# A change to a kernel

A Trainium2 kernel in raw Bass. Each change is traced through the code before it is run; then its result is given, and at the end why.

## The inputs

From the reference program:

~~~python
kernel_name = 'mk_flamingo_gated_d1_seqx_r8_3f3221'
~~~

The reference program's inputs, by name, type and shape:

~~~text
x: float32 [8, 256, 256]
ctx_2048: float32 [8, 1601, 256]
g_xattn: float32 [1]
g_ffn: float32 [1]
L0_xattn_ln_w: float32 [256]
L0_xattn_ln_b: float32 [256]
L0_xattn_wq: float32 [2048, 256]
L0_xattn_wq_scale: float32 []
L0_xattn_q_in_scale: float32 [256]
L0_xattn_wqx: float32 [2048, 256]
L0_xattn_wqx_scale: float32 []
L0_xattn_qx_in_scale: float32 [256]
L0_xattn_wk: float32 [1024, 256]
L0_xattn_wk_scale: float32 []
L0_xattn_k_in_scale: float32 [256]
L0_xattn_wv: float32 [1024, 256]
L0_xattn_wv_scale: float32 []
L0_xattn_v_in_scale: float32 [256]
L0_xattn_w_kv_x: float32 [2048, 256]
L0_xattn_qln_w: float32 [128]
L0_xattn_qln_b: float32 [128]
L0_xattn_kln_w: float32 [128]
L0_xattn_kln_b: float32 [128]
L0_xattn_qxln_w: float32 [128]
L0_xattn_qxln_b: float32 [128]
L0_xattn_kxln_w: float32 [128]
L0_xattn_kxln_b: float32 [128]
L0_xattn_wproj: float32 [256, 4096]
L0_xattn_proj_w_scale: float32 []
L0_xattn_proj_in_scale: float32 []
L0_xattn_proj_smooth: float32 [4096]
L0_ffn_router_w: float32 [8, 256]
L0_ffn_gate_up_proj: float32 [8, 256, 1024]
L0_ffn_down_proj: float32 [8, 512, 256]
L0_ffn_shared_gate_w: float32 [256, 512]
L0_ffn_shared_up_w: float32 [256, 512]
L0_ffn_shared_down_w: float32 [512, 256]
~~~

## The kernel

This version passes the check below. Parts that the changes do not touch are left out, as marked.

~~~python
from contextlib import ExitStack
import concourse.bass as bass
from concourse import mybir
ALU = mybir.AluOpType
ACT = mybir.ActivationFunctionType
AX_X = mybir.AxisListType.X
AX_XY = mybir.AxisListType.XY
F32 = mybir.dt.float32
F16 = mybir.dt.float16
BF16 = mybir.dt.bfloat16
U16 = mybir.dt.uint16
I32 = mybir.dt.int32
P = 128
B, S, H = 8, 256, 256
SC = 1601
G, HPG, D = 8, 2, 128
CK = H // P
ST = S // P
# ... lines 19 to 27 left out
E, I = 8, 512
FC = I // P
LEAD = 2
RING = 3
STEP_JOBS = {0: ["SP0", "KV0"], 1: ["SP1", "KV1"], 2: ["KV2", "KV3"], 3: ["KV4", "KV5"], 4: ["KV6", "OT"], 5: ["ST0"],
             6: ["ST1", "KT0"], 7: ["MS0"], 8: ["MS1", "KT1"], 9: ["MX0", "MX1"], 10: ["NS", "MX2", "MX3"],
# ... lines 34 to 37 left out
ROW_JOBS = G * (PREP_JOBS + 1) + 4
# ... lines 39 to 54 left out
class Jobs:
    def __init__(self, half, const):
        self.half, self.const = half, const
    def slot(self):
        return self.const % 2
    def released_before(self):
        return self.half + self.const // 2
    def ready(self):
        return self.half * 2 + (self.const + 1)
    def back(self, n):
        return Jobs(self.half, self.const - n)
    def step(self):
        self.const += 1
def plan(engine, fori):
    every = PREP_JOBS + 1
    engine.body(-1, G - 1, Jobs(0, 0), attend=False, phase_a=True, new_row=True, ot=False)
    at = PREP_JOBS + 2
    engine.body(0, 0, Jobs(0, at), ot=False)
    at += PREP_JOBS
    def rest(b, last):
        half = b * (ROW_JOBS // 2)
        engine.body(b, 1, Jobs(half, at))
        with fori(0, 2) as i:
            engine.body(b, i * 2 + 2, Jobs(half + i * every, at + every), parity=0, pair=i + 1)
            engine.body(b, i * 2 + 3, Jobs(half + i * every, at + 2 * every), parity=1, pair=i + 1)
        engine.body(b, 6, Jobs(half, at + 5 * every), phase_a=not last)
        engine.body(b, 7, Jobs(half, at + 6 * every + (0 if last else 2)), prep=not last, new_row=not last)
        return half, at + 7 * every + (0 if last else 2)
    with fori(0, B - 1) as b:
        half, n = rest(b, False)
        engine.body(b + 1, 0, Jobs(half, n), pj=True)
    half, n = rest(B - 1, True)
    engine.tail(B - 1, Jobs(half, n - PREP_JOBS))
NEWTON = 3
RSQRT_STEPS = 1 + 3 * NEWTON
def rsqrt(nc, out, v, t, wait):
    yield wait(nc.vector.tensor_scalar(out.bitcast(I32), v.bitcast(I32), -0.5, float(0x5F3759DF), ALU.mult, ALU.add))
    for _ in range(NEWTON):
# ... lines 93 to 96 left out
def moments(nc, stats, n, mean, rstd, tmp, eps, wait):
    me, mo, ve, vo = (stats[:, :, i] for i in (1, 4, 2, 5))
    nc.vector.tensor_tensor(tmp[0], me, mo, ALU.add)
    nc.vector.tensor_tensor(tmp[1], me, mo, ALU.subtract)
# ... lines 101 to 106 left out
def attention_block(nc, a, x1_dram, inv_smooth, slots):
    with ExitStack() as ctx:
        def sb(name, shape, dt):
            return ctx.enter_context(nc.sbuf_tensor(name, shape, dt))
        def sem(name):
            return ctx.enter_context(nc.semaphore(name))
# ... lines 113 to 154 left out
        with nc.sbuf_tensor("w_stage", [P, 4, WC], F32) as w_stage, \
                nc.sbuf_tensor("w_mean", [P, 2, G], F32) as w_mean, nc.sbuf_tensor("scale_in", [P, 4, H], F32) as scale_in, \
                nc.sbuf_tensor("smooth_in", [P, 2, G * 4 * D // P], F32) as smooth_in, nc.Block() as block:
            @block.sync
            def _(sp):
# ... lines 160 to 173 left out
            @block.scalar
            def _(act):
                seen = 0
                for n, (src, hi, lo) in enumerate(loads):
# ... lines 178 to 181 left out
                    nc.scalar.activation(hi, w_stage[:, n % 4, :], ACT.Copy).then_inc(w_hi, 1)
                act.wait_ge(small_loaded, 64)
                nc.scalar.activation(col("coef"), col("gate"), ACT.Tanh).then_inc(coef_step, 1)
            @block.vector
            def _(dve):
# ... lines 187 to 189 left out
                for n, (src, hi, lo) in enumerate(loads):
# ... lines 191 to 193 left out
                    else:
# ... lines 195 to 200 left out
                        nc.vector.tensor_tensor(k_cols, k_cols, w_mean[:, 1, :].unsqueeze(2).to_broadcast([P, G, D]), ALU.subtract)\
                            .then_inc(w_centered, 1)
                        dve.wait_ge(w_hi, seen_hi)
                        nc.vector.tensor_tensor(lo, w_stage[:, n % 4, :], hi, ALU.subtract).then_inc(w_part, 1)
# ... lines 205 to 217 left out
            @block.gpsimd
            def _(pool):
# ... lines 220 to 334 left out
        def order(steps, attend, phase_a):
            if attend or not phase_a:
                return steps
            return [sum(ROUND_JOBS.values(), [])] + [[n for n in names if n[:2] != "XA"] for names in steps]
        class PE(Body):
            def __init__(self, pe):
                self.pe, self.seen = pe, {}
            def start(self, jobs):
                if not (isinstance(jobs.half, int) and jobs.released_before() == 0):
                    self.pe.wait_ge(slot_free[jobs.slot()], jobs.released_before())
                return work[:, jobs.slot(), :]
            def job(self, name, jobs):
# ... lines 347 to 356 left out
                elif kind == "SP":
                    if j == 0 and self.new_row:
                        pe.wait_ge(*self.seen["XA1"])
                    for lo_col, n, t in ((0, 2 * D, 0), (2 * D, D, 1), (3 * D, D, 2), (4 * D, 2 * D, 3)):
                        for i in range(2 * CK):
                            src = (xq_hi, xq_lo)[i % 2]
                            last = nc.tensor.matmul(w[:, lo_col:lo_col + n], src[:, t, i // 2, j * P:(j + 1) * P],
                                                    w_self[:, i // 2, bass.ds(self.wg * GW + lo_col, n)],
                                                    start=(i == 0), stop=(i == 2 * CK - 1))
                elif kind == "KV":
                    pe.wait_ge(ctx_split, (self.row + 1) * CK)
                    t0, n = KV_TILES[j]
                    for t in range(t0, t0 + n):
                        r = rows_of(t)
                        o = w[0:r, (t - t0) * 2 * D:(t - t0 + 1) * 2 * D]
                        for i in range(3 * CK):
                            c, part = i // 3, i % 3
                            last = nc.tensor.matmul(o, (ctx_hi, ctx_hi, ctx_lo)[part][:, c, t * P:t * P + r],
                                                    (wkv_hi, wkv_lo, wkv_hi)[part][:, c, bass.ds(self.wg * 2 * D, 2 * D)],
                                                    start=(i == 0), stop=(i == 3 * CK - 1))
                elif kind == "ST":
# ... lines 378 to 380 left out
                elif kind == "KT":
# ... lines 382 to 386 left out
                elif kind == "MX":
# ... lines 388 to 393 left out
                elif kind == "MS":
# ... lines 395 to 399 left out
                elif kind in ("NS", "NC"):
# ... lines 401 to 405 left out
                elif kind == "OT":
# ... lines 407 to 410 left out
                elif kind == "PJ":
# ... lines 412 to 490 left out
        class ACTE(Body):
            def __init__(self, act):
                self.act = act
            def job(self, name, jobs):
# ... lines 495 to 500 left out
                if kind == "XA":
                    wb = w[:, 0:512].bitcast(BF16).rearrange("p (n s) -> p n s", s=S)
                    for i in range(4):
                        n = j * 4 + i
                        last = nc.scalar.activation(xq_hi[:, n // CK, n % CK, :], wb[:, i, :], ACT.Copy, scale=col("in_scale", n))
                    last.then_inc(xq_hi_done, 1)
                elif kind == "SP":
                    nc.scalar.activation(raw_self[:, j, :], w[:, 0:GW], ACT.Copy).then_inc(raw_self_done, 1)
                    nc.scalar.activation(v_hi[:, pp, j, 0:D], w[:, 3 * D:4 * D], ACT.Copy, scale=col("wv_s"))\
                        .then_inc(vself_hi_done, 1)
                elif kind == "KV":
# ... lines 512 to 514 left out
                    nc.scalar.activation(raw_k[0:r, t0:t0 + n, :], o[:, :, 0:D], ACT.Copy)
                    nc.scalar.activation(v_hi[0:r, pp, ST + t0:ST + t0 + n, 0:D], o[:, :, D:2 * D], ACT.Copy).then_inc(kv_evac, 1)
# ... lines 517 to 522 left out
                elif kind == "ST":
# ... lines 524 to 530 left out
                elif kind == "KT":
# ... lines 532 to 537 left out
                elif kind in ("NS", "NC"):
                    at = Q if kind == "NC" else 0
                    nc.scalar.activation(neg_max[:, pp, at:at + Q], w[0:1, 0:Q], ACT.Copy).then_inc(free, 1)
                elif kind == "OT":
                    self.out_turned(w, free)
                jobs.step()
            def split_ctx(self, c):
                self.act.wait_ge(ctx_loaded, self.b * (16 * CK) + 16 * (CK + c + 1))
                nc.scalar.activation(ctx_hi[:, c, :], ctx_in[:], ACT.Copy).then_inc(ctx_hi_done, 1)
            def out_turned(self, w, free):
                g = self.cat_g
                nc.scalar.activation(catT[:, bass.ds(g * 4, 4), :].rearrange("p c s -> p (c s)"), w.bitcast(BF16)[:, 0:1024],
                                     ACT.Copy).then_inc(free, 1)
# ... lines 551 to 588 left out
        class DVE(Body):
# ... lines 590 to 596 left out
            def norm_tokens(self):
# ... lines 598 to 604 left out
                for rnd in range(2):
# ... lines 606 to 608 left out
                    for i, _ in enumerate(moments(nc, x_stats[:], H, x_mean[:], x_rstd[:], [x_tmp[:, i] for i in range(4)],
# ... lines 610 to 612 left out
                    for st in range(ST):
                        last = nc.vector.tensor_scalar(xt[:, st, :], xt[:, st, :], x_mean[:, st:st + 1], x_rstd[:, st:st + 1],
                                                       ALU.subtract, ALU.mult)
# ... lines 616 to 636 left out
            def job(self, name, jobs):
# ... lines 638 to 641 left out
                if kind == "XA":
                    wb = w[:, 0:512].bitcast(BF16).rearrange("p (n s) -> p n s", s=S)
                    dve.wait_ge(xq_hi_done, (self.b + 1) * 2 + (j + 1))
                    for i in range(4):
                        n = j * 4 + i
                        last = nc.vector.scalar_tensor_tensor(
                            out=xq_lo[:, n // CK, n % CK, :], in0=wb[:, i, :], scalar=col("in_scale", n),
                            in1=xq_hi[:, n // CK, n % CK, :], op0=ALU.mult, op1=ALU.subtract)
                    last.then_inc(free, 1)
                elif kind == "SP":
                    dve.wait_ge(vself_hi_done, self.pr * ST + j + 1)
                    nc.vector.scalar_tensor_tensor(out=v_lo[:, pp, j, :], in0=w[:, 3 * D:4 * D], scalar=col("wv_s"),
                                                   in1=v_hi[:, pp, j, 0:D], op0=ALU.mult, op1=ALU.subtract).then_inc(free, 1)
                    for i, c in enumerate((0, 1, 2, 4, 5)):
                        last = nc.vector.bn_stats(stats[:, j * 5 + i, :], raw_self[:, j, c * P:(c + 1) * P])
                elif kind == "KV":
# ... lines 658 to 661 left out
                    nc.vector.tensor_tensor(v_lo[0:r, pp, ST + t0:ST + t0 + n, :], o[:, :, D:2 * D],
                                            v_hi[0:r, pp, ST + t0:ST + t0 + n, 0:D], ALU.subtract).then_inc(free, 1)
                    for t in range(t0, t0 + n):
                        last = nc.vector.bn_stats(stats[0:r, 10 + t, :], raw_k[0:r, t, :])
                    if j == len(KV_TILES) - 1:
                        for _ in self.norms(last, 1):
# ... lines 668 to 670 left out
                    if j in NORM_JOBS:
                        for _ in range(8):
                            next(self.chain, None)
                elif kind == "ST":
# ... lines 675 to 678 left out
                    nc.vector.tensor_tensor(selfT_lo[:, pp, :, tokens], selfT_f[:, :, tokens], selfT_hi[:, pp, :, tokens],
                                            ALU.subtract).then_inc(selfT_lo_done, 1)
                elif kind == "KT":
# ... lines 682 to 685 left out
                    if j == 1:
                        dve.wait_ge(kxT_hi_done, self.pr * 2 + 2)
                        nc.vector.tensor_tensor(kxT_lo[:, pp, c0:c0 + n], kxT_f[:, c0:c0 + n], kxT_hi[:, pp, c0:c0 + n],
                                                ALU.subtract).then_inc(kxT_lo_done, 1)
                elif kind == "MX":
# ... lines 691 to 695 left out
                elif kind == "MS":
# ... lines 697 to 702 left out
                elif kind == "PJ":
# ... lines 704 to 709 left out
            def norms(self, last, half):
                lo, hi = ((0, 10 + KT_TILES[0][1]), (10 + KT_TILES[0][1], 10 + CT))[half]
                dve, base = self.dve, self.pr * STAT_STEPS + half * (STAT_STEPS // 2)
# ... lines 713 to 722 left out
            def norm_self(self, last):
# ... lines 724 to 726 left out
                for i, c in enumerate((0, 1, 2, 4, 5)):
                    o = raw_self[:, 0, c * P:(c + 1) * P]
                    ins = nc.vector.tensor_scalar(o, o, mean[:, i:i + 1], rstd[:, i:i + 1], ALU.subtract, ALU.mult)
# ... lines 730 to 737 left out
            def low(self, k, ahead=0):
                r = P if k < ST else rows_of(k - ST)
                self.dve.wait_ge(exp_done, (self.pr if ahead else self.at) * NT + (k + 1 + EXP_CREDIT))
                nc.vector.tensor_tensor(p_lo[0:r, k % RING, :], p_f[0:r, k % RING, :], p_hi[0:r, k % RING, :], ALU.subtract)\
# ... lines 742 to 765 left out
            def split_ctx(self, c):
                self.dve.wait_ge(ctx_hi_done, self.b * CK + (CK + c + 1))
                nc.vector.tensor_tensor(ctx_lo[:, c, :], ctx_in[:], ctx_hi[:, c, :], ALU.subtract).then_inc(ctx_split, 1)
            def body(self, b, g, jobs, attend=True, prep=True, ot=True, phase_a=False, new_row=False, pj=False, parity=None, pair=None):
# ... lines 770 to 774 left out
                if not attend:
                    for _ in tokens:
# ... lines 777 to 815 left out
        class Pool(Body):
# ... lines 817 to 821 left out
            def round_difference(self, dst, n, summed, done):
                self.pool.wait_ge(summed, n + 1)
                nc.gpsimd.tensor_tensor(dst, q_sum[:], q_mag[:], ALU.subtract).then_inc(done, 1)
# ... lines 825 to 830 left out
            def body(self, b, g, jobs, attend=True, prep=True, ot=True, phase_a=False, new_row=False, pj=False, parity=None, pair=None):
# ... lines 832 to 837 left out
                for k, names in enumerate(steps):
                    if attend and k % 2 == 0 and k + 1 < NT:
# ... lines 840 to 842 left out
                        nc.gpsimd.tensor_tensor(p_lo[0:r, m % RING, :], p_f[0:r, m % RING, :], p_hi[0:r, m % RING, :],
                                                ALU.subtract).then_inc(plo_pool, 1)
                    if prep and k in NORM_TILES:
                        t0, t1 = NORM_TILES[k][0], sum(NORM_TILES[k])
                        half = int(t0 > 0)
                        pool.wait_ge(stat_step, self.pr * STAT_STEPS + (half + 1) * (STAT_STEPS // 2))
# ... lines 849 to 859 left out
                    for name in names:
                        if name == "KT0":
# ... lines 862 to 865 left out
                            nc.gpsimd.tensor_tensor(kxT_lo[:, self.pp, c0:c0 + n], kxT_f[:, c0:c0 + n],
                                                    kxT_hi[:, self.pp, c0:c0 + n], ALU.subtract).then_inc(kxT_lo_done, 1)
# ... lines 868 to 872 left out
        class SP(Body):
            def __init__(self, sp):
                self.sp = sp
            def load_chunk(self, row, c):
                self.sp.dma_start(ctx_in[:], a["ctxT"][bass.ds(row, 1), c * P:(c + 1) * P, :].rearrange("a p n -> p (a n)"))\
                    .then_inc(ctx_loaded, 16)
            def load_tokens(self, row, to, done):
                self.sp.dma_start(to[:], a["x"][bass.ds(row, 1)].rearrange("a (t p) n -> p (a t) n", p=P)).then_inc(done, 16)
            def body(self, b, g, jobs, attend=True, prep=True, ot=True, phase_a=False, new_row=False, pj=False, parity=None, pair=None):
# ... lines 882 to 897 left out
                if prep:
# ... lines 899 to 901 left out
                    sp.dma_start(smooth[:, self.pp, :], inv_smooth[bass.ds(gp, 1), :].partition_broadcast(P).rearrange("p a n -> p (a n)"))\
                        .then_inc(smooth_loaded[self.pp], 16)
                if pj:
                    names = sum(body_jobs(attend, prep, ot, phase_a, pj), [])
                    self.residual(b - 1, Jobs(jobs.half, jobs.const + names.index("PJ1")))
            def residual(self, row, pj1):
# ... lines 908 to 911 left out
                sp.dma_start(x1_dram[bass.ds(row, 1)].rearrange("a (t p) n -> p (a t) n", p=P), x_res[:]).then_inc(x1_stored, 16)
            def tail(self, b, jobs):
                self.residual(b, Jobs(jobs.half, jobs.const + 2))
        with nc.Block() as block:
            @block.sync
            def _(sp):
# ... lines 918 to 923 left out
            @block.tensor
            def _(pe):
                pe.wait_ge(init_done, 2)
                plan(PE(pe), pe.Fori)
            @block.scalar
            def _(act):
                act.wait_ge(init_done, 2)
                plan(ACTE(act), act.Fori)
            @block.vector
            def _(dve):
# ... lines 934 to 943 left out
            @block.gpsimd
            def _(pool):
                plan(Pool(pool), pool.Fori)
TG = 4
NG = B * ST // TG
TOK = TG * P
TT = B * ST
U = E + 1
NB = TT + E - 1
# ... lines 953 to 955 left out
SHARED_FIRST = 3
STEPS = [("shared", r, c) for r in range(SHARED_FIRST) for c in range(FC)] + [("block", j, 0) for j in range(NB)]\
    + [("shared", r, c) for r in range(SHARED_FIRST, NG) for c in range(FC)]
NS = len(STEPS)
def experts_block(nc, a, x1, x_slots, y_slots, out):
    with ExitStack() as ctx:
        def sb(name, shape, dt):
            return ctx.enter_context(nc.sbuf_tensor(name, shape, dt))
        def sem(name):
            return ctx.enter_context(nc.semaphore(name))
        ident = sb("e_ident", [P, P], F32)
        before = sb("e_before", [P, P], BF16)
        every = sb("e_every", [P, P], BF16)
        gu_hi = sb("gu_hi", [P, CK, U * 2 * I], F16)
        gu_lo = sb("gu_lo", [P, CK, U * 2 * I], F16)
        dn_hi = sb("dn_hi", [P, FC, U * H], F16)
        dn_lo = sb("dn_lo", [P, FC, U * H], F16)
# ... lines 973 to 986 left out
        bT_hi = sb("e_bT_hi", [P, 2, CK, P], F16)
        bT_lo = sb("e_bT_lo", [P, 2, CK, P], F16)
        yb = sb("e_yb", [P, 2, H], F32)
        silu = sb("e_silu", [P, 2, TOK], F32)
        h_f = sb("e_h_f", [P, 2, TOK], F32)
        h_hi = sb("e_h_hi", [P, 2, TOK], F16)
        h_lo = sb("e_h_lo", [P, 2, TOK], F16)
# ... lines 994 to 1017 left out
        gu = ctx.enter_context(nc.psum_tensor("gu", [P, 2, 2, TOK], F32))
# ... lines 1019 to 1027 left out
        router_hi_done = sem("e_router_hi")
        router_done = sem("e_router_done")
        gate_done = sem("e_gate_done")
        x_loaded = [sem(f"e_x{r}_loaded") for r in range(NG)]
        norm_step = sem("e_norm_step")
        normed = sem("e_normed")
        turned = sem("e_turned")
        xT_hi_done = sem("e_xT_hi_done")
        xT_done = sem("e_xT_done")
        logits_done = sem("e_logits_done")
        route_step = sem("e_route_step")
        sig_done = sem("e_sig_done")
        hot_done = sem("e_hot_done")
        ranked = sem("e_ranked")
        expert_done = sem("e_expert_done")
        slot_done = sem("e_slot_done")
        xr_done = sem("e_xr_done")
        scattered = sem("e_scattered")
        xb_loaded = [sem(f"e_xb{i}_loaded") for i in range(3)]
        b_turned = sem("e_b_turned")
        bT_hi_done = sem("e_bT_hi_done")
        bT_done = sem("e_bT_done")
        gu_done = sem("e_gu_done")
        silu_done = sem("e_silu_done")
# ... lines 1052 to 1057 stand in the diff
        yb_stored = [sem("e_yb0_stored"), sem("e_yb1_stored")]
        gathered = [sem(f"e_gathered{r}") for r in range(NG)]
        y_added = sem("e_y_added")
        stored = sem("e_stored")
        NORM_STEPS = 1 + MOMENT_STEPS + 1
        DVE_PARTS = tuple(n for n in range(WP, PARTS) if n % 3 == 0)
        def lo_before(n):
            dve = sum(1 for m in DVE_PARTS if m < n)
            return n - dve, dve
        def staged(n):
            s = stage[:, n % STAGE, :]
            return s if n % WP < CK else s.rearrange("p (c n) -> p c n", c=FC)
        def part(n):
            u, i = n // WP, n % WP
# ... lines 1072 to 1077 stand in the diff
            if dve:
                engine.wait_ge(w_lo_dve, dve)
        with nc.Block() as block:
            @block.sync
            def _(sp):
                def load_part(n):
                    u, i = n // WP, n % WP
                    if n >= STAGE:
                        wait_parts(sp, n - STAGE + 1)
                    if i < CK:
                        src = a["w_gu"][u, i * P:(i + 1) * P, :]
                    else:
                        src = a["w_dn"][u].rearrange("(c p) n -> p c n", p=P)
                    sp.dma_start(staged(n), src).then_inc(w_loaded[n % STAGE], 16)
                for r in range(NG):
                    sp.dma_start(xs[:, r * TG:(r + 1) * TG], x1[r * (TG // ST):(r + 1) * (TG // ST)]
                                 .rearrange("b (t p) n -> p (b t) n", p=P)).then_inc(x_loaded[r], 16)
                    if r == 0:
                        for n in range(WP):
                            load_part(n)
                        sp.dma_start(router[:], a["router"].rearrange("(c p) e -> p c e", p=P)).then_inc(small_loaded, 16)
                        sp.dma_start(gate[:, 0:1], a["g_ffn"].partition_broadcast(P)).then_inc(small_loaded, 16)
                for n in range(WP, PARTS):
                    load_part(n)
# ... lines 1102 to 1114 left out
                for r in range(NG):
                    if r < SHARED_FIRST:
                        sp.wait_ge(y_added, r + 1)
                    else:
                        sp.wait_ge(group_taken, r + 1)
                    sp.dma_start(out[r * (TG // ST):(r + 1) * (TG // ST)].rearrange("b (t p) n -> p (b t) n", p=P),
                                 xs[:, r * TG:(r + 1) * TG]).then_inc(stored, 16)
                sp.wait_ge(stored, 16 * NG)
            @block.tensor
            def _(pe):
                def turn_group(r):
                    pe.wait_ge(normed, r + 1)
                    if r >= 1:
                        pe.wait_ge(xT_done, r)
                    for t in range(TG):
                        for k in range(CK):
                            last = nc.tensor.transpose(turn[:, k, t * P:(t + 1) * P], xn[:, r * TG + t, k * P:(k + 1) * P], ident[:])
                    last.then_inc(turned, 1)
                def turn_block(j):
                    pe.wait_ge(xb_loaded[j % 3], 16 * (j // 3 + 1))
                    if j >= 2:
                        pe.wait_ge(bT_done, j - 1)
                    for k in range(CK):
                        last = nc.tensor.transpose(turn[:, j % 2, k * P:(k + 1) * P], xb[:, j % 3, k * P:(k + 1) * P], ident[:])
# ... lines 1139 to 1146 stand in the diff
                        if s == 0:
                            pe.wait_ge(w_lo_pool, CK)
                        for half in range(2):
                            for i in range(3 * CK):
                                k, p = i // 3, i % 3
                                o = half * I + c * P
                                last = nc.tensor.matmul(gu[:, s % 2, half, :], (gu_hi, gu_lo, gu_hi)[p][:, k, o:o + P],
                                                        (xT_hi, xT_hi, xT_lo)[p][:, k, n * TOK:(n + 1) * TOK],
                                                        start=(i == 0), stop=(i == 3 * CK - 1))
                    else:
                        if n == 0:
                            wait_parts(pe, PARTS)
# ... lines 1159 to 1175 stand in the diff
                                pe.wait_ge(w_lo_pool, WP)
                            elif n < SHARED_FIRST:
                                pe.wait_ge(group_taken, n)
                            else:
                                pe.wait_ge(group_taken, n)
                                pe.wait_ge(y_taken, NB)
                        for t in range(TG):
                            for i in range(3):
                                last = nc.tensor.matmul(acc[:, t, :], (h_hi, h_hi, h_lo)[i][:, s % 2, t * P:(t + 1) * P],
                                                        (dn_hi, dn_lo, dn_hi)[i][:, c, 0:H],
                                                        start=(c == 0 and i == 0 and t % 2 == 0),
                                                        stop=(c == FC - 1 and i == 2), skip_group_check=True)
                    else:
                        if n < 2:
                            pe.wait_ge(group_taken, SHARED_FIRST)
                        else:
                            pe.wait_ge(y_taken, n - 1)
                        e = self_expert[n]
                        for m in range(FC):
                            for i in range(3):
                                last = nc.tensor.matmul(acc[:, (n % 2) * 2, :], (h_hi, h_hi, h_lo)[i][:, s % 2, m * P:(m + 1) * P],
                                                        (dn_hi, dn_lo, dn_hi)[i][:, m, bass.ds(e * H, H)],
                                                        start=(m == 0 and i == 0), stop=(m == FC - 1 and i == 2))
                    last.then_inc(down_done, 1)
                def logits():
                    pe.wait_ge(xT_done, NG)
# ... lines 1202 to 1211 left out
                    flat = hot[:].rearrange("p t e -> p (t e)")
                    nc.tensor.matmul(turn[:, 1, 0:TT * E], before[:], flat, start=True, stop=False, skip_group_check=True)
                    for t in range(TT - 1):
                        o = turn[:, 1, (t + 1) * E:TT * E].rearrange("p (t e) -> p t e", e=E)
                        nc.tensor.matmul(o, every[:], hot[:, t:t + 1, :].to_broadcast([P, TT - 1 - t, E]),
                                         start=False, stop=(t == TT - 2), skip_group_check=True)
                    nc.tensor.matmul(turn[:, 1, TT * E:2 * TT * E], every[:], flat, start=False, stop=True, skip_group_check=True)\
                        .then_inc(ranked, 1)
                self_expert = {}
                def load_expert(j):
                    if j == 0:
                        pe.wait_ge(expert_done, 1)
                    self_expert[j] = pe.value_load(expert[0:1, j:j + 1], min_val=0, max_val=E)
                pe.wait_ge(tables_made, 1)
                turn_group(0)
                gate_up(0)
                turn_group(1)
                gate_up(1)
                turn_group(2)
                for s in range(NS):
                    if s == 1:
                        turn_group(3)
                    if s == 2:
                        logits()
# ... lines 1236 to 1241 stand in the diff
                            if STEPS[ahead][1] == 0:
                                turn_block(0)
# ... lines 1244 to 1250 stand in the diff
                    act.wait_ge(w_loaded[n % STAGE], 16 * (n // STAGE + 1))
                    nc.scalar.activation(part(n)[0], staged(n), ACT.Copy).then_inc(w_hi, 1)
                def turned_hi(r):
                    act.wait_ge(turned, r + 1)
                    nc.scalar.activation(xT_hi[:, :, r * TOK:(r + 1) * TOK], turn[:], ACT.Copy).then_inc(xT_hi_done, 1)
                def block_hi(j):
                    act.wait_ge(b_turned, j + 1)
                    nc.scalar.activation(bT_hi[:, j % 2], turn[:, j % 2, 0:CK * P].rearrange("p (k n) -> p k n", k=CK), ACT.Copy)\
                        .then_inc(bT_hi_done, 1)
                def gate_silu(s):
                    act.wait_ge(gu_done, s + 1)
                    if s >= 2:
# ... lines 1263 to 1272 stand in the diff
                    if j >= 2:
                        act.wait_ge(yb_stored[j % 2], 16 * (j // 2))
                    nc.scalar.activation(yb[:, j % 2, :], acc[:, (j % 2) * 2, :], ACT.Copy, scale=gate[:, 1:2]).then_inc(y_taken, 1)
                for n in range(WP):
                    split_hi(n)
                act.wait_ge(small_loaded, 32)
                nc.scalar.activation(router_hi[:], router[:], ACT.Copy).then_inc(router_hi_done, 1)
                nc.scalar.activation(gate[:, 1:2], gate[:, 0:1], ACT.Tanh).then_inc(gate_done, 1)
                turned_hi(0)
                n = WP
                for s in range(NS):
                    if s < 3:
                        turned_hi(s + 1)
                    gate_silu(s)
                    if s == 3:
                        act.wait_ge(logits_done, 1)
                        act.wait_ge(route_step, 1)
                        nc.scalar.activation(sig[:], top[:], ACT.Tanh, scale=0.5).then_inc(sig_done, 1)
                    for _ in range(3):
                        if n < PARTS and s >= 1:
                            split_hi(n)
                            n += 1
                    kind, j, c = STEPS[s]
                    ahead = s + 2
                    if ahead < NS and STEPS[ahead][0] == "block" and STEPS[ahead][1] == 0:
                        block_hi(0)
# ... lines 1299 to 1308 stand in the diff
                    dve.wait_ge(w_hi, n + 1)
                    hi, lo = part(n)
                    nc.vector.tensor_tensor(lo, staged(n), hi, ALU.subtract).then_inc(w_lo_dve, 1)
                n_norm = [0]
                def norm_wait(ins):
                    n_norm[0] += 1
                    ins.then_inc(norm_step, 1)
                    dve.wait_ge(norm_step, n_norm[0])
                def norm(r):
                    t0, t1 = r * TG, (r + 1) * TG
                    dve.wait_ge(x_loaded[r], 16)
                    for t in range(t0, t1):
                        last = nc.vector.bn_stats(stats[:, t, :], xs[:, t, :])
                    norm_wait(last)
                    for _ in moments(nc, stats[:, t0:t1], H, mean[:, t0:t1], rstd[:, t0:t1], [tmp[:, i, t0:t1] for i in range(4)],
                                     eps[:, t0:t1], norm_wait):
                        pass
                    for t in range(t0, t1):
                        last = nc.vector.tensor_scalar(xn[:, t, :], xs[:, t, :], mean[:, t:t + 1], rstd[:, t:t + 1],
                                                       ALU.subtract, ALU.mult)
                    last.then_inc(normed, 1)
                def turned_lo(r):
                    dve.wait_ge(xT_hi_done, r + 1)
                    nc.vector.tensor_tensor(xT_lo[:, :, r * TOK:(r + 1) * TOK], turn[:], xT_hi[:, :, r * TOK:(r + 1) * TOK],
                                            ALU.subtract).then_inc(xT_done, 1)
                def block_lo(j):
                    dve.wait_ge(bT_hi_done, j + 1)
                    nc.vector.tensor_tensor(bT_lo[:, j % 2], turn[:, j % 2, 0:CK * P].rearrange("p (k n) -> p k n", k=CK),
                                            bT_hi[:, j % 2], ALU.subtract).then_inc(bT_done, 1)
# ... lines 1338 to 1345 stand in the diff
                        dve.wait_ge(gate_done, 1)
                    if r == NG - 1:
                        dve.wait_ge(y_added, NG)
                    x = xs[:, r * TG:(r + 1) * TG]
                    ins = nc.vector.scalar_tensor_tensor(out=x, in0=acc[:], scalar=gate[:, 1:2], in1=x, op0=ALU.mult, op1=ALU.add)
                    ins.then_inc(group_taken, 1)
                def add_routed(r):
                    dve.wait_ge(gathered[r], 16 * TG)
                    if r < SHARED_FIRST:
                        dve.wait_ge(group_taken, r + 1)
                    x = xs[:, r * TG:(r + 1) * TG]
                    nc.vector.tensor_tensor(x, x, xn[:, r * TG:(r + 1) * TG], ALU.add).then_inc(y_added, 1)
                m = [0]
                def route(ins):
                    m[0] += 1
                    ins.then_inc(route_step, 1)
                    dve.wait_ge(route_step, m[0])
                over_e = [P, TT, E]
                def choose():
                    lg = turn[:, 0, 0:TT * E].rearrange("p (t e) -> p t e", e=E)
                    dve.wait_ge(logits_done, 1)
                    route(nc.vector.tensor_reduce(top[:], lg, AX_X, ALU.max))
                    route(nc.vector.tensor_tensor(cand[:], lg, top[:].unsqueeze(2).to_broadcast(over_e), ALU.is_equal))
                    dve.wait_ge(tables_made, 1)
# ... lines 1370 to 1378 left out
                def assign():
# ... lines 1380 to 1387 left out
                    route(nc.vector.tensor_tensor(begin[:], end[:], used[:], ALU.subtract))
# ... lines 1389 to 1394 left out
                    route(nc.vector.tensor_tensor(past[:], end[0:1].unsqueeze(1).to_broadcast([1, NB, E]), number[:], ALU.is_le))
                    route(nc.vector.tensor_reduce(expert_f[:], past[:], AX_X, ALU.add))
                    nc.vector.tensor_scalar(expert[:], expert_f[:], float(E - 1), 1.0, ALU.min, ALU.add).then_inc(expert_done, 1)
                norm_wait(nc.vector.memset(eps[:], EPS))
                norm(0)
                norm(1)
                turned_lo(0)
                norm(2)
                dve.wait_ge(router_hi_done, 1)
                nc.vector.tensor_tensor(router_lo[:], router[:], router_hi[:], ALU.subtract).then_inc(router_done, 1)
                parts = list(DVE_PARTS)
                for s in range(NS):
                    if s < 3:
                        if s == 1:
                            norm(3)
                        turned_lo(s + 1)
                    hidden(s)
                    if s == 3:
                        choose()
                        scaled(0, 4)
                    if s == 4:
                        scaled(4, 10)
                    if s == 5:
                        scaled(10, TT)
                        assign()
                    if s >= 2 and parts:
                        split_lo(parts.pop(0))
                    ahead = s + 2
                    if ahead < NS and STEPS[ahead][0] == "block" and STEPS[ahead][1] == 0:
                        assert not parts
# ... lines 1425 to 1430 stand in the diff
                        add_routed(STEPS[s][2])
                take_group(NG - 1, NS - 1)
            @block.gpsimd
            def _(pool):
                def split_lo(n):
                    pool.wait_ge(w_hi, n + 1)
                    hi, lo = part(n)
                    nc.gpsimd.tensor_tensor(lo, staged(n), hi, ALU.subtract).then_inc(w_lo_pool, 1)
                def hidden_lo(s):
                    pool.wait_ge(h_hi_done, s + 1)
                    nc.gpsimd.tensor_tensor(h_lo[:, s % 2, :], h_f[:, s % 2, :], h_hi[:, s % 2, :], ALU.subtract).then_inc(h_split, 1)
                nc.gpsimd.memset(ident[:], 0.0).then_inc(table_step, 1)
                nc.gpsimd.memset(before[:], 1.0).then_inc(table_step, 1)
                nc.gpsimd.memset(every[:], 1.0)
                nc.gpsimd.memset(upto[:], 0.0).then_inc(table_step, 1)
                for e in range(E):
                    nc.gpsimd.memset(order[:, :, e:e + 1], float(e - E))
                for t in range(TT):
                    nc.gpsimd.memset(fill[:, :, t:t + 1], float(t * P))
                for j in range(NB):
                    nc.gpsimd.memset(number[:, j, :], float(j))
                pool.wait_ge(table_step, 3)
                for e in range(E):
                    nc.gpsimd.memset(upto[:, e, 0:e + 1], 1.0)
                nc.gpsimd.affine_select(out=before[:], in_=before[:], compare_op=ALU.is_gt, fill=0.0, base=0,
                                        pattern=[[1, P]], channel_multiplier=-1)
                nc.gpsimd.affine_select(out=ident[:], in_=ident[:], compare_op=ALU.not_equal, fill=1.0, base=0,
                                        pattern=[[-1, P]], channel_multiplier=1).then_inc(tables_made, 1)
                parts = [n for n in range(PARTS) if n not in DVE_PARTS]
# ... lines 1460 to 1466 stand in the diff
                    if s == 6:
                        pool.wait_ge(slot_done, 1)
                        for t in range(TT):
                            pool.wait_ge(xr_done, t + 1)
                            nc.gpsimd.indirect_dma_start(out=x_slots, out_offset=bass.IndirectOffsetOnAxis(ap=slot[:, t:t + 1], axis=0),
                                                         in_=xn[:, t, :], in_offset=None).then_inc(scattered, 16)
                    if s == NS - FC:
                        pool.wait_ge(yb_stored[0], 16 * ((NB + 1) // 2))
                        pool.wait_ge(yb_stored[1], 16 * (NB // 2))
                        for t in range(TT):
                            nc.gpsimd.indirect_dma_start(out=xn[:, t, :], out_offset=None, in_=y_slots,
                                                         in_offset=bass.IndirectOffsetOnAxis(ap=slot[:, t:t + 1], axis=0))\
                                .then_inc(gathered[t // TG], 16)
def program(nc, a, out):
    inv_smooth = nc.dram_tensor("inv_smooth", (G, 4 * D), F32, kind="Internal").ap()
    x1 = nc.dram_tensor("x1", (B, S, H), F32, kind="Internal").ap()
    x_slots = nc.dram_tensor("x_slots", (NB * P, H), F32, kind="Internal").ap()
    y_slots = nc.dram_tensor("y_slots", (NB * P, H), F32, kind="Internal").ap()
    attention_block(nc, a, x1, inv_smooth, x_slots)
    experts_block(nc, a, x1, x_slots, y_slots, out)
_IN_SCALES = ["L0_xattn_q_in_scale", "L0_xattn_k_in_scale", "L0_xattn_v_in_scale", "L0_xattn_qx_in_scale"]
def kernel(**inputs):
    import numpy as np
    import concourse.bacc as bacc
# ... lines 1491 to 1527 left out
~~~

## The check

Each version is built for the chip and then run in the instruction-level simulator with its race detector on. The run must end, and the outputs must be finite and agree with the reference within bounds. A version can fail by a data race, a semaphore race, a deadlock, NaN or inf, wrong values, a read of memory that it has not written, or a refusal by the build. The simulator fills memory that was never written with NaN and refuses most reads of bytes that still belong to an earlier tile.

## Change 1, to the kernel above

~~~diff
--- before.py
+++ after.py
@@ -1052,6 +1052,8 @@
         h_made = sem("e_h_made")
         h_hi_done = sem("e_h_hi_done")
         h_split = sem("e_h_split")
+        hT_done = sem("e_hT_done")
+        b_split = sem("e_b_split")
         down_done = sem("e_down_done")
         group_taken = sem("e_group_taken")
         y_taken = sem("e_y_taken")
@@ -1072,6 +1074,12 @@
             if i < CK:
                 return tuple(w[:, i, u * (2 * I):(u + 1) * (2 * I)] for w in (gu_hi, gu_lo))
             return tuple(w[:, :, u * H:(u + 1) * H] for w in (dn_hi, dn_lo))
+        shared_before = [sum(1 for kind, _, _ in STEPS[:s] if kind == "shared") for s in range(NS + 1)]
+        def wait_split(engine, s):
+            if STEPS[s][0] == "shared":
+                engine.wait_ge(h_split, shared_before[s] + 1)
+            else:
+                engine.wait_ge(b_split, STEPS[s][1] + 1)
         def wait_parts(engine, n):
             pool, dve = lo_before(n)
             engine.wait_ge(w_lo_pool, pool)
@@ -1139,8 +1147,10 @@
                     last.then_inc(b_turned, 1)
                 def gate_up(s):
                     kind, n, c = STEPS[s]
-                    if s >= 2:
+                    if s >= 2 and STEPS[s - 2][0] == "shared":
                         pe.wait_ge(h_made, s - 1)
+                    elif s >= 2:
+                        pe.wait_ge(b_split, STEPS[s - 2][1] + 1)
                     if kind == "shared":
                         if c == 0:
                             pe.wait_ge(xT_done, n + 1)
@@ -1159,17 +1169,20 @@
                         e = self_expert[n]
                         pe.wait_ge(bT_done, n + 1)
                         for half in range(2):
-                            for m in range(FC):
-                                for i in range(3 * CK):
-                                    k, p = i // 3, i % 3
-                                    last = nc.tensor.matmul(gu[:, s % 2, half, m * P:(m + 1) * P],
-                                                            (gu_hi, gu_lo, gu_hi)[p][:, k, bass.ds(e * (2 * I) + (half * I + m * P), P)],
-                                                            (bT_hi, bT_hi, bT_lo)[p][:, n % 2, k, :],
-                                                            start=(i == 0), stop=(i == 3 * CK - 1))
+                            for i in range(3 * CK):
+                                k, p = i // 3, i % 3
+                                last = nc.tensor.matmul(gu[:, s % 2, half, :], (bT_hi, bT_hi, bT_lo)[p][:, n % 2, k, :],
+                                                        (gu_hi, gu_lo, gu_hi)[p][:, k, bass.ds(e * (2 * I) + half * I, I)],
+                                                        start=(i == 0), stop=(i == 3 * CK - 1))
                     last.then_inc(gu_done, 1)
+                def turn_hidden(s):
+                    pe.wait_ge(h_made, s + 1)
+                    for m in range(FC):
+                        last = nc.tensor.transpose(gu[:, s % 2, 0, m * P:(m + 1) * P], h_f[:, s % 2, m * P:(m + 1) * P], ident[:])
+                    last.then_inc(hT_done, 1)
                 def down(s):
                     kind, n, c = STEPS[s]
-                    pe.wait_ge(h_split, s + 1)
+                    wait_split(pe, s)
                     if kind == "shared":
                         if c == 0:
                             if s == 0:
@@ -1236,6 +1249,10 @@
                     if s == 5:
                         ranks()
                     ahead = s + 2
+                    if STEPS[s][0] == "block":
+                        turn_hidden(s)
+                    if s >= 1 and STEPS[s - 1][0] == "block":
+                        down(s - 1)
                     if ahead < NS:
                         if STEPS[ahead][0] == "block":
                             load_expert(STEPS[ahead][1])
@@ -1244,7 +1261,8 @@
                         gate_up(ahead)
                         if STEPS[ahead][0] == "block" and STEPS[ahead][1] + 1 < NB:
                             turn_block(STEPS[ahead][1] + 1)
-                    down(s)
+                    if STEPS[s][0] == "shared":
+                        down(s)
             @block.scalar
             def _(act):
                 def split_hi(n):
@@ -1263,10 +1281,14 @@
                         act.wait_ge(h_made, s - 1)
                     nc.scalar.activation(silu[:, s % 2, :], gu[:, s % 2, 0, :], ACT.Silu).then_inc(silu_done, 1)
                 def hidden_hi(s):
-                    act.wait_ge(h_made, s + 1)
                     if s >= 2:
                         act.wait_ge(down_done, s - 1)
-                    nc.scalar.activation(h_hi[:, s % 2, :], h_f[:, s % 2, :], ACT.Copy).then_inc(h_hi_done, 1)
+                    if STEPS[s][0] == "shared":
+                        act.wait_ge(h_made, s + 1)
+                        nc.scalar.activation(h_hi[:, s % 2, :], h_f[:, s % 2, :], ACT.Copy).then_inc(h_hi_done, 1)
+                    else:
+                        act.wait_ge(hT_done, STEPS[s][1] + 1)
+                        nc.scalar.activation(h_hi[:, s % 2, :], gu[:, s % 2, 0, :], ACT.Copy).then_inc(h_hi_done, 1)
                 def take_block(s):
                     j = STEPS[s][1]
                     act.wait_ge(down_done, s + 1)
@@ -1299,10 +1321,10 @@
                     if ahead < NS and STEPS[ahead][0] == "block" and STEPS[ahead][1] + 1 < NB:
                         block_hi(STEPS[ahead][1] + 1)
                     hidden_hi(s)
-                    if s >= 1 and STEPS[s - 1][0] == "block":
-                        if s == 1 + SHARED_FIRST * FC:
+                    if s >= 2 and STEPS[s - 2][0] == "block":
+                        if s == 2 + SHARED_FIRST * FC:
                             act.wait_ge(gate_done, 1)
-                        take_block(s - 1)
+                        take_block(s - 2)
             @block.vector
             def _(dve):
                 def split_lo(n):
@@ -1338,8 +1360,11 @@
                 def hidden(s):
                     dve.wait_ge(silu_done, s + 1)
                     if s >= 2:
-                        dve.wait_ge(h_split, s - 1)
+                        wait_split(dve, s - 2)
                     nc.vector.tensor_tensor(h_f[:, s % 2, :], silu[:, s % 2, :], gu[:, s % 2, 1, :], ALU.mult).then_inc(h_made, 1)
+                def hidden_lo(s):
+                    dve.wait_ge(h_hi_done, s + 1)
+                    nc.vector.tensor_tensor(h_lo[:, s % 2, :], gu[:, s % 2, 0, :], h_hi[:, s % 2, :], ALU.subtract).then_inc(b_split, 1)
                 def take_group(r, s):
                     dve.wait_ge(down_done, s + 1)
                     if r == 0:
@@ -1425,6 +1450,8 @@
                         block_lo(0)
                     if ahead < NS and STEPS[ahead][0] == "block" and STEPS[ahead][1] + 1 < NB:
                         block_lo(STEPS[ahead][1] + 1)
+                    if STEPS[s][0] == "block":
+                        hidden_lo(s)
                     if s >= 1 and STEPS[s - 1][0] == "shared" and STEPS[s - 1][2] == FC - 1:
                         take_group(STEPS[s - 1][1], s - 1)
                     if STEPS[s][0] == "shared" and STEPS[s][1] == NG - 1:
@@ -1460,7 +1487,8 @@
                 for _ in range(WP):
                     split_lo(parts.pop(0))
                 for s in range(NS):
-                    hidden_lo(s)
+                    if STEPS[s][0] == "shared":
+                        hidden_lo(s)
                     for _ in range(2):
                         if parts and s >= 1:
                             split_lo(parts.pop(0))
~~~

### Trace

Step 1. The hunks in order.
- Semaphores: adds `hT_done` and `b_split`.
- Helper: `shared_before` and `wait_split(engine, s)`. A shared step waits on `h_split`, a block step on `b_split`.
- PE `gate_up`: the reuse wait for `gu[:, s % 2]` becomes `b_split` when step s-2 is a block. The block product swaps operands: `bT` stationary, weights moving, output `gu[:, s % 2, half, :]`.
- PE `turn_hidden`: four transposes of `h_f` into `gu[:, s % 2, 0, :]`, then `hT_done`. `down` uses `wait_split`.
- PE main loop: `turn_hidden(s)` and `down(s - 1)` for blocks before `gate_up(ahead)`; shared `down(s)` stays at the end.
- ACT `hidden_hi`: a block reads `gu[:, s % 2, 0, :]` after `hT_done`. `take_block` moves from s-1 to s-2.
- DVE: `hidden` uses `wait_split`; new `hidden_lo` reads `gu` and increments `b_split`, called after `block_lo`.
- Pool: `hidden_lo` only for shared steps.

Step 2. Sizes. FC = 4, CK = 2, TT = 16, NG = 4, NB = 16 + 8 - 1 = 23. STEPS holds 12 shared (s = 0..11), 23 blocks (s = 12..34, j = s - 12) and 4 shared (s = 35..38); NS = 39. For s = 14, `shared_before` is 12; for s = 35 it is 12, so the Pool increment wanted is 13, which matches Pool running only shared steps.

Step 3. Is the new product legal and correctly shaped? `lhsT` is `bT_*[:, n % 2, k, :]`, [128, 128]; the moving operand is [128, 512] F16; the output is 512 fp32, exactly 2 KiB, one bank. The Trainium skill's PSUM page limits one matmul output to one bank, so this fits. Each `half` has its own bank and one start/stop chain of 6. The result is tokens by I. The transpose of `h_f[:, s % 2, m*P:(m+1)*P]` gives I-chunk m by tokens, in columns m*P onward, which is what `down` takes as `h_hi[:, s % 2, m * P:(m + 1) * P]`. Transpose input, identity and output are all F32. The data flow is right.

Step 4. Can the transposes overwrite `gu[:, s % 2, 0, :]` while ACT still reads it for Silu? `turn_hidden` waits `h_made` ≥ s+1; that increment comes from `hidden(s)`, which waited `silu_done` ≥ s+1. The Silu read is complete, and the DVE read of half 1 is complete too.

Step 5. ACT and DVE both read bank `gu[:, s % 2, 0]` in the block form. Do they collide? DVE's `hidden_lo` waits `h_hi_done` ≥ s+1, incremented by the ACT copy. Serial. The next writer, `gate_up(s+2)`, waits `b_split` ≥ j+1, after both reads.

Step 6. Order of `down_done`. At s = 11 the shared `down(11)` is issued. At s = 12 there is none. At s = 13 `down(12)`, at s = 34 `down(33)`, at s = 35 `down(34)` then `down(35)`. The sequence stays monotone, so `down_done` ≥ s+1 still means step s.

Step 7. Shared steps 0..11: `wait_split` gives `h_split` ≥ s+1 for `down(s)` and s-1 for `hidden(s)`, the old values. PE's `gate_up(ahead)` waits `h_made` ≥ ahead-1 = s+1, as before. At s = 10: `load_expert(0)`, `turn_block(0)`, `gate_up(12)` with `h_made` ≥ 11, `turn_block(1)`. At s = 11: `gate_up(13)` with `h_made` ≥ 12, `turn_block(2)`. After these `b_turned` reaches 3. ACT at s = 10 runs `block_hi(0)` and `block_hi(1)`, needing 1 and 2; at s = 11 `block_hi(2)`, needing 3. Those are met.

Step 8. First block step, s = 12, ahead = 14 (block j = 2). Does the new wait in `gate_up(14)` fit with the order on the other engines? PE's queue at s = 12:
- `turn_hidden(12)`: waits `h_made` ≥ 13.
- `gate_up(14)`: `elif s >= 2: pe.wait_ge(b_split, STEPS[s - 2][1] + 1)`, thus `b_split` ≥ 1.
- only then `turn_block(STEPS[ahead][1] + 1)` = `turn_block(3)`, which takes `b_turned` from 3 to 4.

The printed lines put `turn_block` after `gate_up(ahead)`; the only earlier one is guarded by `STEPS[ahead][1] == 0`, which is false for j = 2.

Step 9. Who raises `b_split` to 1? Only DVE's `hidden_lo(12)`. It waits `h_hi_done` ≥ 13, which is raised by ACT's `hidden_hi(12)`. ACT's queue at s = 12:
- `gate_silu(12)`: `gu_done` ≥ 13, met by `gate_up(12)`.
- `if ahead < NS and STEPS[ahead][0] == "block" ...: block_hi(STEPS[ahead][1] + 1)` = `block_hi(3)`, with `act.wait_ge(b_turned, j + 1)`, so `b_turned` ≥ 4.
- then `hidden_hi(12)`.

ACT stops in `block_hi(3)` with `b_turned` = 3. PE stops in `gate_up(14)` with `b_split` = 0. The fourth `b_turned` increment sits behind PE's wait, and `hidden_hi(12)` sits behind ACT's wait. That is a cycle.

Step 10. Could something break it? Instructions of one engine's program pass its waits in program order, and the PE reorder that the Trainium skill's TensorE page describes only pulls LDWEIGHTS ahead, not a transpose past a semaphore wait. `b_turned` has no other incrementer in the printed lines: only `turn_block`. DVE is a second link of the same kind: `block_lo(3)` waits `bT_hi_done` ≥ 4 and stands before `hidden_lo(12)`. In the earlier version the reuse wait of `gate_up(14)` was `h_made` ≥ 13, raised by `hidden(12)`, which precedes `block_lo` on DVE and needs `gate_silu(12)`, which precedes `block_hi` on ACT. The new wait reaches past those positions.

Step 11. Remaining places, briefly. `take_block(s - 2)` runs at s = 14..36 and covers j = 0..22. The PE wait `y_taken` ≥ n-1 in `down` for block n at iteration n+13 needs `take_block` of step n+10, made by ACT at iteration n+12, so no cycle there. `down` for shared n = 3 waits `y_taken` ≥ 23 at PE iteration 35, while `take_block(34)` is on ACT at s = 36 after `gate_silu(36)` and `hidden_hi(36)`. `hidden_hi(36)` needs only `down_done` ≥ 35, that is `down(34)`, issued before `down(35)`, and `gate_up(36)` is issued at s = 34. This closes. Nothing racy appears before s = 12.

Step 12. The cycle of steps 8 and 9 does not depend on timing or data: every schedule reaches s = 12 and stops with PE on `b_split` ≥ 1, ACT on `b_turned` ≥ 4 and DVE on `bT_hi_done` ≥ 4. No earlier race or wrong operand was found in the changed lines. The forecast is a deadlock at the first block step.

Verdict before the run: it deadlocks (chance of passing: 3 in 100).

### Result

The version deadlocked.

~~~text
DeadlockException: Deadlock detected!
simulate(): machine quiescent with 10 timeline(s) still parked — deadlock:
  Core 0: ACT waits for PE, PE waits for DVE, DVE waits for ACT.
  The program has branches, so an instruction said to be still to come may never run.
  Core 0: ACT is stuck at I-17625 (Activation, kernel.py:1276): e_b_turned (Sem196) is 3 and must be >= 4. PE I-15025 (Matmult, kernel.py:1146) would add 1, but comes 23 instructions after I-14977, where PE is stuck; 19 more instructions would add to it.
  Core 0: PE is stuck at I-14977 (EventSemaphore, just before kernel.py:1174): e_b_split (Sem205) is 0 and must be >= 1. DVE I-18192 (TensorTensor, kernel.py:1367) would add 1, but comes 1 instruction after I-18190, where DVE is stuck; 22 more instructions would add to it.
  Core 0: DVE is stuck at I-18190 (TensorTensor, kernel.py:1358): e_bT_hi_done (Sem197) is 3 and must be >= 4. ACT I-17625 (Activation, kernel.py:1276) would add 1, but ACT is stuck at it; 19 more instructions would add to it.
  Core 0: PL is stuck at I-18563 (TensorTensor, kernel.py:1468): e_h_hi_done (Sem202) is 12 and must be >= 36. ACT I-17628 (Activation, kernel.py:1291) would add 1
~~~

## Trying a fix

Steps 8 and 9 hold: `e_b_turned` 3 below 4, `e_b_split` 0 below 1, `e_bT_hi_done` 3 below 4. `turn_block` must precede `gate_up`. Likewise `take_block(34)` sits behind `hidden_hi(36)`, whose `h_made` 37 follows `add_routed(0)`, which needs the gathers after that block's store.

~~~diff
--- before.py
+++ after.py
@@ -1259,7 +1259,7 @@
                             if STEPS[ahead][1] == 0:
                                 turn_block(0)
-                        gate_up(ahead)
                         if STEPS[ahead][0] == "block" and STEPS[ahead][1] + 1 < NB:
                             turn_block(STEPS[ahead][1] + 1)
+                        gate_up(ahead)
                     if STEPS[s][0] == "shared":
                         down(s)
@@ -1319,11 +1319,11 @@
                     if ahead < NS and STEPS[ahead][0] == "block" and STEPS[ahead][1] == 0:
                         block_hi(0)
-                    if ahead < NS and STEPS[ahead][0] == "block" and STEPS[ahead][1] + 1 < NB:
-                        block_hi(STEPS[ahead][1] + 1)
-                    hidden_hi(s)
                     if s >= 2 and STEPS[s - 2][0] == "block":
                         if s == 2 + SHARED_FIRST * FC:
                             act.wait_ge(gate_done, 1)
                         take_block(s - 2)
+                    if ahead < NS and STEPS[ahead][0] == "block" and STEPS[ahead][1] + 1 < NB:
+                        block_hi(STEPS[ahead][1] + 1)
+                    hidden_hi(s)
             @block.vector
             def _(dve):
~~~

At s = 12 `turn_block(3)` needs only `bT_done` 2, so ACT and DVE can proceed to raise `b_split`. Its `b_turned` increment still follows `gate_up(13)`, the reader of block 1's `bT` slot. `take_block(34)` now needs only `down(34)` and an earlier store, so the gathers can start before `hidden(36)`. The left-out SP queue, which likely loads `xb` and stores `yb`, is the main risk; a pass is likely. Chance of passing: 85 in 100.

The patched version passed the check.

The run passed with both hunks, though neither was run alone and no chip was used. The patch cures both cycles. It gives up slack: `gate_up(14)` now queues behind block 3's `xb` load, and `hidden_hi` behind `yb_stored`. "must precede" is too strong: `hidden_hi` before `block_hi` with `hidden_lo` before `block_lo` also breaks the first. "needs only `bT_done` 2" omits `xb_loaded[0]` ≥ 32; "needs only `down(34)`" omits `gate_silu(36)` ahead.

## Why change 1 failed

A wait blocks everything behind it in its queue. The message reports the first cycle; the second is read from the code alone. Before the change, PE waited on `h_made` ≥ 13, raised by `hidden(12)`, which precedes `block_lo` on DVE and needs nothing behind `block_hi` on ACT. The same rule covers a moved drain: it must not stand behind a wait for a signal that itself needs the drain.

A chip would hang too. The Trainium skill's page on debugging hangs lists unsatisfiable semaphore waits as a cause.

The trace in hindsight. The forecast of a deadlock at the first block step was right, and steps 8 and 9 decided it.

Step 11 is false where it says "`hidden_hi(36)` needs only `down_done` ≥ 35" and "This closes". Step 36 is shared, so `hidden_hi(36)` also waits on `h_made` ≥ 37, which leads to the second cycle. The failing version stopped before it could show that cycle. The patched version lacks it, since `take_block(34)` now precedes `hidden_hi(36)`.

To carry over. When a buffer-reuse wait is switched to a later signal, list what each engine must pass in program order before raising it, and check that none of it depends on work queued behind that wait. Repeat this at the last iterations for any moved drain such as `take_block`.
